# A change to a kernel

A Trainium2 kernel in raw Bass. Each change is traced through the code before it is run; then its result is given, and at the end why.

## The inputs

From the reference program:

~~~python
kernel_name = 'mk_adaln_ffn_d1_seqx_r4_045ed9'
_drawn_inputs = setup_inputs
def setup_inputs(seed: int=0):
    np.random.seed(seed)
    _w = jnp.asarray
    def _rec_inputs():
        import jax
        import jax.numpy as jnp
        _rk = jax.random.key(seed)
        x = -1.394e-06 + 0.9999 * jax.random.normal(jax.random.fold_in(_rk, 1), (64, 64, 512), jnp.float32)
        _lenS = 64 - jax.random.randint(jax.random.fold_in(_rk, 7), (64,), 0, max(1, 64 // 4) + 1, jnp.int32)
        _lenS2 = 64 - jax.random.randint(jax.random.fold_in(_rk, 8), (64,), 0, max(1, 64 // 4) + 1, jnp.int32)
        cond_2048 = -0.00499425 + 1.0058 * jax.random.normal(jax.random.fold_in(_rk, 11), (64, 512), jnp.float32)
        return (x, cond_2048)
    x, cond_2048 = _rec_inputs()
    def _L0_cond_setup():
        import jax, jax.numpy as jnp
        import numpy as np
        B, T, D = (16, 128, 512)
        key = jax.random.key(seed)
        k0, k1, k2, k3 = jax.random.split(key, 4)
        scale = 1.0 / np.sqrt(D)
        return {'initial_state': jax.random.normal(k0, (B, D), jnp.float32), 'inputs': jax.random.normal(k1, (B, T, D), jnp.float32), 'W_ih': jax.random.normal(k2, (D, 3 * D), jnp.float32) * scale, 'W_hh': jax.random.normal(k3, (D, 3 * D), jnp.float32) * scale, 'b_ih': jnp.zeros((3 * D,), jnp.float32), 'b_hh': jnp.zeros((3 * D,), jnp.float32)}
    _L0_cond_all = _L0_cond_setup()
    _L0_cond_in = {k: v for k, v in _L0_cond_all.items() if k in ('W_ih', 'W_hh', 'b_ih', 'b_hh')}
    del _L0_cond_all
    def _L0_ffn_setup():
        import jax, jax.numpy as jnp
        import numpy as np
        EPS = 1e-07
        def per_token_quant_int8(x, eps=EPS):
            absmax = jnp.max(jnp.abs(x), axis=-1, keepdims=True)
            scale = jnp.maximum(absmax, eps) / 127.0
            q = jnp.clip(jnp.round(x / scale), -128, 127).astype(jnp.int8)
            return (q, scale)
        key = jax.random.key(seed)
        k1, k2, k3, k4 = jax.random.split(key, 4)
        B, S, IN, OUT = (4, 1024, 512, 512)
        x = jax.random.normal(k1, (B, S, IN), dtype=jnp.float32)
        weight = jax.random.randint(k2, (OUT, IN), -127, 128, dtype=jnp.int32).astype(jnp.int8)
        w_scale = jax.random.uniform(k3, (OUT, 1), dtype=jnp.float32) * 0.01 + 0.0001
        bias = jax.random.normal(k4, (OUT,), dtype=jnp.float32)
        return {'x': x, 'weight': weight, 'w_scale': w_scale, 'bias': bias}
    _L0_ffn_all = _L0_ffn_setup()
    _L0_ffn_in = {k: v for k, v in _L0_ffn_all.items() if k in ('weight', 'w_scale', 'bias')}
    del _L0_ffn_all
    return {'x': x, 'cond_2048': cond_2048, 'L0_cond_W_ih': _L0_cond_in['W_ih'], 'L0_cond_W_hh': _L0_cond_in['W_hh'], 'L0_cond_b_ih': _L0_cond_in['b_ih'], 'L0_cond_b_hh': _L0_cond_in['b_hh'], 'L0_ffn_weight': _L0_ffn_in['weight'], 'L0_ffn_w_scale': _L0_ffn_in['w_scale'], 'L0_ffn_bias': _L0_ffn_in['bias']}
def setup_inputs(seed=0):
    import zlib
    import numpy as np
    out = dict(_drawn_inputs(seed))
    spreads = {'L0_cond_b_ih': (0.0, 0.1), 'L0_cond_b_hh': (0.0, 0.1)}
    factors = {}
    for name, (base, spread) in spreads.items():
        noise = np.random.default_rng([zlib.crc32(name.encode()), seed]).standard_normal(out[name].shape)
        drawn = base * np.exp(spread * noise) if base else spread * noise
        out[name] = jnp.asarray(drawn.astype(out[name].dtype))
    for name, factor in factors.items():
        out[name] = (out[name] * factor).astype(out[name].dtype)
    return out
~~~

## The kernel

This version passes the check below.

~~~python
from contextlib import ExitStack
import concourse.bass as bass
from concourse import mybir
def gru_int8_kernel(nc, x_cols, x, cond, W_ih, W_hh, b_ih, b_hh, weight_t, w_scale, ffn_bias, out):
    F32, F32R = mybir.dt.float32, mybir.dt.float32r
    BF16, F16 = mybir.dt.bfloat16, mybir.dt.float16
    I8, I32 = mybir.dt.int8, mybir.dt.int32
    ALU, ACT = mybir.AluOpType, mybir.ActivationFunctionType
    AXIS_X = mybir.AxisListType.X
    B, T, D = x.shape
    P = 128
    K = D // P
    HALF = D // 2
    G = 3 * D
    RZ = 2 * HALF
    PAIRS = T // 2
    BODY = 4
    TRIPS = T // BODY
    FILL = 2
    RING = BODY
    N0 = 2 * RZ
    EPS, QMAX = 1e-7, 127.0
    MAGIC = 1.5 * 2.0 ** 23
    ctx = ExitStack()
    with ctx:
        def sb(name, shape, dt=F32):
            return ctx.enter_context(nc.sbuf_tensor(name, shape, dt))
        def bank(name):
            return ctx.enter_context(nc.psum_tensor(name, [P, 512], F32))
        def sem(name):
            return ctx.enter_context(nc.semaphore(name))
        whh = sb("whh", [P, K, G])
        wih = sb("wih", [P, K, G])
        wih_hi = sb("wih_hi", [P, K, G], F32R)
        wih_lo = sb("wih_lo", [P, K, G], F32R)
        ffn_w8 = sb("ffn_w8", [P, K, D // 4], I32)
        ffn_w = sb("ffn_w", [P, K, D], BF16)
        bias_rows = sb("bias_rows", [1, 2, G])
        bias_hn = sb("bias_hn", [P, HALF])
        bias_rzn = sb("bias_rzn", [P, 3 * HALF])
        warm = sb("warm", [P, 4 * P], BF16)
        wscale_row = sb("wscale_row", [P, D])
        fbias_row = sb("fbias_row", [P, D])
        ident = sb("ident", [P, P])
        ones = sb("ones", [P, P])
        x_raw = sb("x_raw", [P, 2, K, P])
        x_hi = sb("x_hi", [P, 2, K, P], F32R)
        x_lo = sb("x_lo", [P, 2, K, P], F32R)
        gi = sb("gi", [P, 2, 2, 3 * HALF])
        h = sb("h", [P, 2, HALF])
        hT = sb("hT", [P, RING, K, B])
        rz = sb("rz", [P, RZ])
        omz = sb("omz", [P, HALF])
        zh = sb("zh", [P, HALF])
        absmax = sb("absmax", [P, 1])
        absmax_other = sb("absmax_other", [P, 1])
        scale = sb("scale", [P, 2, 1])
        inv = sb("inv", [P, 1])
        inv_wide = sb("inv_wide", [P, P])
        scaled = sb("scaled", [P, K, P])
        rounded = sb("rounded", [P, K, P])
        q = sb("q", [P, K, P], BF16)
        acc_scaled = sb("acc_scaled", [P, D])
        ffn16 = sb("ffn16", [P, D], F16)
        x_tok = sb("x_tok", [P, 2, D])
        y_tok = sb("y_tok", [P, 2, D])
        tail_acc = sb("tail_acc", [P, D])
        tail_ffn16 = sb("tail_ffn16", [P, D], F16)
        ps_rz, ps_n, ps_hT = bank("ps_rz"), bank("ps_n"), bank("ps_hT")
        ps_gi = [bank("ps_gi_rz0"), bank("ps_gi_rz1"), bank("ps_gi_n")]
        ps_tok, ps_ffn = bank("ps_tok"), bank("ps_ffn")
        gate = ps_n[:, HALF:]
        wih_loaded = [sem(f"wih_loaded{piece}") for piece in range(3 * K)]
        whh_loaded = [sem(f"whh_loaded{k}") for k in range(K)]
        biases_loaded, h0_loaded = sem("biases_loaded"), sem("h0_loaded")
        ffn_consts_loaded, w8_loaded = sem("ffn_consts_loaded"), sem("w8_loaded")
        zeroed, ident_ready, ones_ready = sem("zeroed"), sem("ident_ready"), sem("ones_ready")
        warm_ready, bias_rz_done, bias_n_done = sem("warm_ready"), sem("bias_rz_done"), sem("bias_n_done")
        biases_ready, ffn_w_ready = sem("biases_ready"), sem("ffn_w_ready")
        wih_hi_ready, wih_lo_ready = sem("wih_hi_ready"), sem("wih_lo_ready")
        x_loaded = [sem("x_loaded0"), sem("x_loaded1")]
        x_hi_ready, x_lo_ready = sem("x_hi_ready"), sem("x_lo_ready")
        gi_done = [sem(f"gi_done{i}") for i in range(3)]
        gi_used = [sem(f"gi_used{i}") for i in range(3)]
        rz_done, n_done = sem("rz_done"), sem("n_done")
        rz_pre_ready, rz_ready = sem("rz_pre_ready"), sem("rz_ready")
        hn_b_ready, r_hn_ready = sem("hn_b_ready"), sem("r_hn_ready")
        n_pre_ready, n_ready = sem("n_pre_ready"), sem("n_ready")
        omz_ready, zh_ready = sem("omz_ready"), sem("zh_ready")
        omz_n_ready, h_ready = sem("omz_n_ready"), sem("h_ready")
        hT_done, hT_ready = sem("hT_done"), sem("hT_ready")
        absmax_ready, absmax_other_ready = sem("absmax_ready"), sem("absmax_other_ready")
        scale_ready, inv_ready, inv_wide_ready = sem("scale_ready"), sem("inv_ready"), sem("inv_wide_ready")
        inv_cols_done, scaled_ready = sem("inv_cols_done"), sem("scaled_ready")
        rounded_ready, q_ready, ffn_done = sem("rounded_ready"), sem("q_ready"), sem("ffn_done")
        acc_scaled_ready, ffn16_ready, y_ready = sem("acc_scaled_ready"), sem("ffn16_ready"), sem("y_ready")
        tail_acc_ready, tail_ffn16_ready, tail_y_ready = sem("tail_acc_ready"), sem("tail_ffn16_ready"), sem("tail_y_ready")
        tail_ffn_done = [sem("tail_ffn_done0"), sem("tail_ffn_done1")]
        x_tok_loaded = [sem("x_tok_loaded0"), sem("x_tok_loaded1")]
        y_stored = [sem("y_stored0"), sem("y_stored1")]
        def wait(eng, semaphore, count):
            if not (isinstance(count, int) and count <= 0):
                eng.wait_ge(semaphore, count)
        LAST = PAIRS - 1
        WARM = 10
        def is_last(trip):
            return isinstance(trip, int) and trip == TRIPS - 1
        def is_pair(p):
            return not isinstance(p, int) or 0 <= p < PAIRS
        def steps(eng, body):
            for trip in range(FILL):
                body(trip)
            with eng.Fori(FILL, TRIPS - 1) as trip:
                body(trip)
            body(TRIPS - 1)
        x_steps = x.rearrange("b t d -> t b d")
        out_steps = out.rearrange("b t d -> t b d")
        def finish_y(eng, p, s):
            if is_pair(p):
                eng.wait_ge(acc_scaled_ready, p + 1)
                wait(eng, y_ready, p)
                eng.tensor_tensor(ffn16[:], acc_scaled[:], fbias_row[:], ALU.add).then_inc(ffn16_ready, 1)
                eng.wait_ge(ffn16_ready, p + 1)
                eng.wait_ge(x_tok_loaded[s], 16 * (p - s) + 32)
                wait(eng, y_stored[s], 16 * (p - s))
                eng.tensor_tensor(y_tok[:, s], x_tok[:, s], ffn16[:], ALU.add).then_inc(y_ready, 1)
        block = ctx.enter_context(nc.Block())
        @block.sync
        def _(sp):
            def load_x(p, s):
                if is_pair(p):
                    wait(sp, x_hi_ready, p - 1)
                    wait(sp, x_lo_ready, p - 1)
                    sp.dma_start(x_raw[:, s].rearrange("p k n -> p (k n)"),
                                 x_cols[bass.ds(p, 1)].rearrange("a p m -> (a p) m")
                                 ).then_inc(x_loaded[s], 16)
            def load_x_tok(p, s):
                if is_pair(p):
                    wait(sp, y_ready, p - 1)
                    for t2 in range(2):
                        sp.dma_start(x_tok[t2 * B:(t2 + 1) * B, s], x_steps[bass.ds(2 * p + t2, 1)]
                                     ).then_inc(x_tok_loaded[s], 16)
            def store_y(p, s):
                if is_pair(p):
                    sp.wait_ge(y_ready, p + 1)
                    for t2 in range(2):
                        sp.dma_start(out_steps[bass.ds(2 * p + t2, 1)], y_tok[t2 * B:(t2 + 1) * B, s]
                                     ).then_inc(y_stored[s], 16)
            load_x(0, 0)
            for piece in range(3 * K):
                k, cols = piece // 3, slice((piece % 3) * RZ, (piece % 3 + 1) * RZ)
                sp.dma_start(wih[:, k, cols], W_ih[k * P:(k + 1) * P, cols]).then_inc(wih_loaded[piece], 16)
                if piece == 0:
                    for v, vec in enumerate((b_ih, b_hh)):
                        sp.dma_start(bias_rows[:, v], vec.rearrange("(a n) -> a n", a=1)).then_inc(biases_loaded, 16)
            for half in range(2):
                sp.dma_start(h[half * B:(half + 1) * B, 0], cond[:, half * HALF:(half + 1) * HALF]
                             ).then_inc(h0_loaded, 16)
            load_x(1, 1)
            for j in range(2):
                for k in (j, 2 + j):
                    sp.dma_start(whh[:, k], W_hh[k * P:(k + 1) * P]).then_inc(whh_loaded[k], 16)
            sp.dma_start(ffn_w8[:], weight_t.rearrange("(k p) n -> p k n", p=P)).then_inc(w8_loaded, 16)
            sp.dma_start(wscale_row[:], w_scale.rearrange("n a -> a n").broadcast_to([P, D])
                         ).then_inc(ffn_consts_loaded, 16)
            sp.dma_start(fbias_row[:], ffn_bias.rearrange("(a n) -> a n", a=1).broadcast_to([P, D])
                         ).then_inc(ffn_consts_loaded, 16)
            def body(trip):
                for s in range(2):
                    pair = 2 * trip + s
                    load_x(pair + 2, s)
                    load_x_tok(pair - 1, 1 - s)
                    store_y(pair - 2, s)
            steps(sp, body)
            load_x_tok(LAST, 1)
            store_y(LAST - 1, 0)
            for side in range(2):
                cols = slice(side * HALF, (side + 1) * HALF)
                sp.wait_ge(tail_y_ready, side + 1)
                for t2 in range(2):
                    sp.dma_start(out_steps[T - 2 + t2, :, cols], y_tok[t2 * B:(t2 + 1) * B, 1, cols]
                                 ).then_inc(y_stored[1], 16)
            sp.wait_ge(y_stored[0], 32 * (PAIRS // 2))
            sp.wait_ge(y_stored[1], 32 * (PAIRS // 2) + 32)
        @block.gpsimd
        def _(pool):
            pool.memset(ident[:], 0.0).then_inc(zeroed, 1)
            pool.wait_ge(zeroed, 1)
            pool.affine_select(out=ident[:], in_=ident[:], compare_op=ALU.not_equal, fill=1.0, base=0,
                               pattern=[[-1, P]], channel_multiplier=1).then_inc(ident_ready, 1)
            def split_x_lo(p, s):
                if is_pair(p):
                    wait(pool, gi_done[2], p - 1)
                    pool.wait_ge(x_hi_ready, p + 1)
                    pool.tensor_tensor(x_lo[:, s], x_raw[:, s], x_hi[:, s].bitcast(F32), ALU.subtract
                                       ).then_inc(x_lo_ready, 1)
            for p in range(2):
                split_x_lo(p, p)
            pool.wait_ge(h0_loaded, 32)
            pool.wait_ge(ffn_consts_loaded, 32)
            def body(trip):
                for s in range(BODY):
                    t = BODY * trip + s
                    pair, ps = 2 * trip + s // 2, s // 2
                    wait(pool, h_ready, t)
                    pool.wait_ge(rz_ready, t + 1)
                    pool.tensor_tensor(zh[:], rz[:, HALF:RZ], h[:, s % 2], ALU.mult).then_inc(zh_ready, 1)
                    pool.tensor_scalar(omz[:], rz[:, HALF:RZ], -1.0, 1.0, ALU.mult, ALU.add
                                       ).then_inc(omz_ready, 1)
                    if s % 2 == 0:
                        split_x_lo(pair + 2, ps)
                    else:
                        finish_y(pool, pair - 2, ps)
            steps(pool, body)
            finish_y(pool, LAST - 1, 0)
        @block.scalar
        def _(act):
            def split_x_hi(p, s):
                if is_pair(p):
                    wait(act, gi_done[2], p - 1)
                    act.wait_ge(x_loaded[s], 8 * (p - s) + 16)
                    act.activation(x_hi[:, s], x_raw[:, s], ACT.Copy).then_inc(x_hi_ready, 1)
            def copy_hT(t_next, slot):
                act.wait_ge(hT_done, t_next + 1)
                act.activation(hT[:, slot].rearrange("p k b -> p (k b)"), ps_hT[:, 0:2 * P], ACT.Copy
                               ).then_inc(hT_ready, 1)
            split_x_hi(0, 0)
            for piece in range(3 * K):
                k, cols = piece // 3, slice((piece % 3) * RZ, (piece % 3 + 1) * RZ)
                act.wait_ge(wih_loaded[piece], 16)
                act.activation(wih_hi[:, k, cols], wih[:, k, cols], ACT.Copy).then_inc(wih_hi_ready, 1)
            split_x_hi(1, 1)
            copy_hT(0, 0)
            def body(trip):
                for s in range(BODY):
                    t = BODY * trip + s
                    pair = 2 * trip + s // 2
                    act.wait_ge(rz_pre_ready, t + 1)
                    act.activation(rz[:], ps_rz[:], ACT.Sigmoid).then_inc(rz_ready, 1)
                    act.wait_ge(n_pre_ready, t + 1)
                    act.activation(gate, gate, ACT.Tanh).then_inc(n_ready, 1)
                    if s % 2 == 0:
                        wait(act, scaled_ready, pair - 1)
                    copy_hT(t + 1, (s + 1) % RING)
                    if s % 2 == 0:
                        split_x_hi(pair + 2, s // 2)
            steps(act, body)
        @block.vector
        def _(dve):
            dve.memset(warm[:], 0.0).then_inc(warm_ready, 1)
            dve.memset(ones[:], 1.0).then_inc(ones_ready, 1)
            for piece in range(3 * K):
                k, cols = piece // 3, slice((piece % 3) * RZ, (piece % 3 + 1) * RZ)
                dve.wait_ge(wih_hi_ready, piece + 1)
                dve.tensor_tensor(wih_lo[:, k, cols], wih[:, k, cols], wih_hi[:, k, cols].bitcast(F32), ALU.subtract
                                  ).then_inc(wih_lo_ready, 1)
                if piece == 2:
                    dve.wait_ge(bias_rz_done, 1)
                    dve.tensor_copy(bias_rzn[:, 0:RZ], ps_rz[:])
                    dve.wait_ge(bias_n_done, 1)
                    dve.tensor_copy(bias_rzn[:, RZ:], ps_n[:, 0:HALF])
                    dve.tensor_copy(bias_hn[:], ps_n[:, HALF:]).then_inc(biases_ready, 1)
            dve.wait_ge(biases_ready, 1)
            def take_gi(p, ps, i):
                if not is_pair(p):
                    return
                dve.wait_ge(gi_done[i], p + 1)
                for t2 in range(2):
                    tok = slice(t2 * B, (t2 + 1) * B)
                    for half in ((i,) if i < 2 else (0, 1)):
                        rows = slice(half * B, (half + 1) * B)
                        cols = slice(0, RZ) if i < 2 else slice(RZ, 3 * HALF)
                        src = ps_gi[i][tok, 0:RZ] if i < 2 else ps_gi[i][tok, half * HALF:(half + 1) * HALF]
                        last = dve.tensor_tensor(gi[rows, ps, t2, cols], src, bias_rzn[rows, cols], ALU.add)
                last.then_inc(gi_used[i], 1)
            def row_max(u, buf, t2, ps):
                if not isinstance(u, int) or u >= 0:
                    own, other = slice(t2 * B, (t2 + 1) * B), slice((1 - t2) * B, (2 - t2) * B)
                    dve.wait_ge(h_ready, u + 1)
                    dve.tensor_reduce(absmax[:], h[:, buf], AXIS_X, ALU.max, apply_absolute_value=True
                                      ).then_inc(absmax_ready, 1)
                    dve.wait_ge(absmax_ready, u + 1)
                    dve.tensor_scalar(absmax_other[own], absmax[other], EPS, None, ALU.max
                                      ).then_inc(absmax_other_ready, 1)
                    dve.wait_ge(absmax_other_ready, u + 1)
                    dve.tensor_scalar(scale[own, ps], absmax[own], absmax_other[own], 1.0 / QMAX, ALU.max, ALU.mult
                                      ).then_inc(scale_ready, 1)
            def invert(p, ps, rows, u, nth):
                if is_pair(p):
                    dve.wait_ge(scale_ready, u + 1)
                    dve.reciprocal(inv[rows], scale[rows, ps]).then_inc(inv_ready, 1)
                    dve.wait_ge(inv_ready, nth + 1)
                    wait(dve, inv_cols_done, nth)
                    dve.tensor_scalar(inv_wide[rows], ones[rows], inv[rows], None, ALU.mult
                                      ).then_inc(inv_wide_ready, 1)
            def quantize_last(t2, nth, cols, slot):
                tok = slice(t2 * B, (t2 + 1) * B)
                dve.wait_ge(inv_cols_done, nth + 1)
                if t2 == 1:
                    dve.wait_ge(hT_ready, T + 1)
                dve.wait_ge(rounded_ready, nth)
                dve.tensor_tensor(scaled[:, :, tok], hT[:, slot],
                                  cols[:, tok].rearrange("p (a b) -> p a b", a=1).broadcast_to([P, K, B]), ALU.mult
                                  ).then_inc(scaled_ready, 1)
                dve.wait_ge(scaled_ready, nth + 1)
                dve.tensor_scalar(rounded[:, :, tok], scaled[:, :, tok], MAGIC, MAGIC + 127.0, ALU.add, ALU.min
                                  ).then_inc(rounded_ready, 1)
                dve.wait_ge(rounded_ready, nth + 1)
                dve.wait_ge(ffn_done, LAST)
                dve.tensor_scalar(q[:, :, tok], rounded[:, :, tok], MAGIC - 128.0, MAGIC, ALU.max, ALU.subtract
                                  ).then_inc(q_ready, 1)
            def quantize(p, ps):
                if is_pair(p):
                    slots = (1, 2) if ps == 0 else (3, 0)
                    dve.wait_ge(inv_cols_done, p + 1)
                    wait(dve, rounded_ready, p)
                    for t2 in range(2):
                        tok = slice(t2 * B, (t2 + 1) * B)
                        last = dve.tensor_tensor(scaled[:, :, tok], hT[:, slots[t2]],
                                                 ps_tok[:, tok].rearrange("p (a b) -> p a b", a=1
                                                                          ).broadcast_to([P, K, B]), ALU.mult)
                    last.then_inc(scaled_ready, 1)
                    dve.wait_ge(scaled_ready, p + 1)
                    dve.tensor_scalar(rounded[:], scaled[:], MAGIC, MAGIC + 127.0, ALU.add, ALU.min
                                      ).then_inc(rounded_ready, 1)
                    dve.wait_ge(rounded_ready, p + 1)
                    wait(dve, ffn_done, p)
                    dve.tensor_scalar(q[:], rounded[:], MAGIC - 128.0, MAGIC, ALU.max, ALU.subtract
                                      ).then_inc(q_ready, 1)
            def scale_acc(p, ps):
                if is_pair(p):
                    dve.wait_ge(ffn_done, p + 1)
                    wait(dve, ffn16_ready, p)
                    dve.scalar_tensor_tensor(acc_scaled[:], ps_ffn[:], scale[:, ps], wscale_row[:],
                                             ALU.mult, ALU.mult).then_inc(acc_scaled_ready, 1)
            for i in range(3):
                take_gi(0, 0, i)
            dve.wait_ge(w8_loaded, 16)
            dve.tensor_copy(ffn_w[:].rearrange("p k n -> p (k n)"),
                            ffn_w8[:].rearrange("p k n -> p (k n)").bitcast(I8)).then_inc(ffn_w_ready, 1)
            dve.wait_ge(ffn_consts_loaded, 32)
            def body(trip):
                for s in range(BODY):
                    t = BODY * trip + s
                    pair, ps, t2 = 2 * trip + s // 2, s // 2, s % 2
                    if t2 == 0:
                        take_gi(pair + 1, 1 - ps, 0)
                        quantize(pair - 2, ps)
                    else:
                        take_gi(pair + 1, 1 - ps, 1)
                        take_gi(pair + 1, 1 - ps, 2)
                        scale_acc(pair - 2, ps)
                        if is_last(trip) and s == BODY - 1:
                            quantize(LAST - 1, 0)
                    dve.wait_ge(rz_done, t + 1)
                    dve.wait_ge(gi_used[0], pair + 1)
                    dve.wait_ge(gi_used[1], pair + 1)
                    dve.tensor_tensor(ps_rz[:], ps_rz[:], gi[:, ps, t2, 0:RZ], ALU.add
                                      ).then_inc(rz_pre_ready, 1)
                    row_max(t - 1, s % 2, 1 - t2, 1 - ps if t2 == 0 else ps)
                    dve.wait_ge(n_done, t + 1)
                    dve.tensor_tensor(gate, ps_n[:, 0:HALF], bias_hn[:], ALU.add
                                      ).then_inc(hn_b_ready, 1)
                    dve.wait_ge(hn_b_ready, t + 1)
                    dve.wait_ge(rz_ready, t + 1)
                    dve.tensor_tensor(gate, gate, rz[:, 0:HALF], ALU.mult).then_inc(r_hn_ready, 1)
                    dve.wait_ge(r_hn_ready, t + 1)
                    dve.wait_ge(gi_used[2], pair + 1)
                    dve.tensor_tensor(gate, gate, gi[:, ps, t2, RZ:], ALU.add
                                      ).then_inc(n_pre_ready, 1)
                    if t2 == 0:
                        invert(pair - 1, 1 - ps, slice(0, P), t - 1, pair - 1)
                    elif is_last(trip) and s == BODY - 1:
                        invert(LAST, 1, slice(0, B), T - 2, LAST)
                    dve.wait_ge(n_ready, t + 1)
                    dve.wait_ge(omz_ready, t + 1)
                    dve.tensor_tensor(gate, gate, omz[:], ALU.mult).then_inc(omz_n_ready, 1)
                    dve.wait_ge(omz_n_ready, t + 1)
                    dve.wait_ge(zh_ready, t + 1)
                    dve.tensor_tensor(h[:, (s + 1) % 2], gate, zh[:], ALU.add).then_inc(h_ready, 1)
            steps(dve, body)
            row_max(T - 1, 0, 1, 1)
            invert(LAST, 1, slice(B, P), T - 1, LAST + 1)
            quantize_last(0, LAST, ps_tok, 3)
            quantize_last(1, LAST + 1, ps_gi[0], 0)
            scale_acc(LAST - 1, 0)
            dve.wait_ge(x_tok_loaded[1], 16 * (LAST - 1) + 32)
            dve.wait_ge(y_stored[1], 16 * (LAST - 1))
            for side, acc in enumerate((ps_rz, ps_n)):
                cols = slice(side * HALF, (side + 1) * HALF)
                dve.wait_ge(tail_ffn_done[side], 1)
                dve.scalar_tensor_tensor(tail_acc[:, cols], acc[:, 0:HALF], scale[:, 1], wscale_row[:, cols],
                                         ALU.mult, ALU.mult).then_inc(tail_acc_ready, 1)
                dve.wait_ge(tail_acc_ready, side + 1)
                dve.tensor_tensor(tail_ffn16[:, cols], tail_acc[:, cols], fbias_row[:, cols], ALU.add
                                  ).then_inc(tail_ffn16_ready, 1)
                dve.wait_ge(tail_ffn16_ready, side + 1)
                dve.tensor_tensor(y_tok[:, 1, cols], x_tok[:, 1, cols], tail_ffn16[:, cols], ALU.add
                                  ).then_inc(tail_y_ready, 1)
        @block.tensor
        def _(pe):
            PARTS = ((x_hi, wih_hi), (x_lo, wih_hi), (x_hi, wih_lo))
            def gi_matmuls(p, ps, i, k_range):
                if not is_pair(p):
                    return
                if k_range[0] == 0:
                    wait(pe, gi_used[i], p)
                    pe.wait_ge(x_lo_ready, p + 1)
                cols = slice(i * RZ, (i + 1) * RZ)
                for k in k_range:
                    for part, (xs, ws) in enumerate(PARTS):
                        last = pe.matmul(ps_gi[i][:], xs[:, ps, k], ws[:, k, cols],
                                         start=(k == 0 and part == 0), stop=(k == K - 1 and part == 2))
                if k_range[-1] == K - 1:
                    last.then_inc(gi_done[i], 1)
            def transpose_h(t_next, buf):
                for j in range(2):
                    last = pe.transpose(ps_hT[:, j * P:(j + 1) * P], h[:, buf, j * P:(j + 1) * P], ident[:])
                last.then_inc(hT_done, 1)
            chunks = [(j, half, 2 * half + j) for j in range(2) for half in range(2)]
            def h_products(slot, first):
                for i, (j, kh, k) in enumerate(chunks):
                    if first:
                        pe.wait_ge(whh_loaded[k], 16)
                    for half in range(2):
                        last = pe.matmul(ps_rz[half * B:(half + 1) * B, :], hT[:, slot, 2 * j + kh],
                                         whh[:, k, half * RZ:(half + 1) * RZ], start=(i == 0), stop=(i == K - 1))
                last.then_inc(rz_done, 1)
                for i, (j, kh, k) in enumerate(chunks):
                    for half in range(2):
                        last = pe.matmul(ps_n[half * B:(half + 1) * B, 0:HALF], hT[:, slot, 2 * j + kh],
                                         whh[:, k, N0 + half * HALF:N0 + (half + 1) * HALF],
                                         start=(i == 0), stop=(i == K - 1))
                last.then_inc(n_done, 1)
            def transpose_inv(p, nth, cols):
                if is_pair(p):
                    pe.wait_ge(inv_wide_ready, nth + 1)
                    pe.transpose(cols[:, 0:P], inv_wide[:], ident[:]).then_inc(inv_cols_done, 1)
            def ffn_products(p):
                if is_pair(p):
                    pe.wait_ge(q_ready, p + 1)
                    wait(pe, acc_scaled_ready, p)
                    for i, (j, kh, k) in enumerate(chunks):
                        last = pe.matmul(ps_ffn[:], q[:, 2 * j + kh], ffn_w[:, k], start=(i == 0), stop=(i == K - 1))
                    last.then_inc(ffn_done, 1)
            def first_gi(piece, part):
                k, i = piece // 3, piece % 3
                xs, ws = PARTS[part]
                last = pe.matmul(ps_gi[i][:], xs[:, 0, k], ws[:, k, i * RZ:(i + 1) * RZ],
                                 start=(k == 0 and part == 0), stop=(k == K - 1 and part == 2))
                if k == K - 1 and part == 2:
                    last.then_inc(gi_done[i], 1)
            pe.wait_ge(warm_ready, 1)
            for _ in range(WARM):
                pe.matmul(ps_ffn[:], warm[:, 0:P], warm[:], start=True, stop=True)
            pe.wait_ge(ones_ready, 1)
            pe.wait_ge(biases_loaded, 32)
            vecs = [bias_rows[:, v].rearrange("p (g h c) -> p g h c", g=3, h=2) for v in range(2)]
            for v in range(2):
                for half in range(2):
                    last = pe.matmul(ps_rz[half * B:(half + 1) * B, :], ones[0:1, 0:B], vecs[v][:, 0:2, half],
                                     start=(v == 0), stop=(v == 1))
            last.then_inc(bias_rz_done, 1)
            for v in range(2):
                for half in range(2):
                    last = pe.matmul(ps_n[half * B:(half + 1) * B, v * HALF:(v + 1) * HALF], ones[0:1, 0:B],
                                     vecs[v][:, 2, half], start=True, stop=True)
            last.then_inc(bias_n_done, 1)
            for piece in range(3 * K):
                pe.wait_ge(wih_hi_ready, piece + 1)
                first_gi(piece, 0)
                if piece == 0:
                    pe.wait_ge(x_lo_ready, 1)
                first_gi(piece, 1)
                if piece > 0:
                    pe.wait_ge(wih_lo_ready, piece)
                    first_gi(piece - 1, 2)
            pe.wait_ge(wih_lo_ready, 3 * K)
            first_gi(3 * K - 1, 2)
            pe.wait_ge(ident_ready, 1)
            pe.wait_ge(h0_loaded, 32)
            transpose_h(0, 0)
            gi_matmuls(1, 1, 0, range(K))
            gi_matmuls(1, 1, 1, range(K - 1))
            def body(trip):
                for s in range(BODY):
                    t = BODY * trip + s
                    pair, ps, t2 = 2 * trip + s // 2, s // 2, s % 2
                    pe.wait_ge(hT_ready, t + 1)
                    if isinstance(t, int) and t == 0:
                        pe.wait_ge(biases_ready, 1)
                    h_products(s, isinstance(t, int) and t == 0)
                    if t2 == 0:
                        gi_matmuls(pair + 1, 1 - ps, 1, range(K - 1, K))
                        ffn_products(pair - 2)
                        gi_matmuls(pair + 1, 1 - ps, 2, range(K - 1))
                        if is_last(trip) and s == BODY - 2:
                            transpose_inv(LAST - 1, LAST - 1, ps_tok)
                    else:
                        if is_last(trip) and s == BODY - 1:
                            ffn_products(LAST - 1)
                            transpose_inv(LAST, LAST, ps_tok)
                        else:
                            transpose_inv(pair - 1, pair - 1, ps_tok)
                        gi_matmuls(pair + 2, ps, 0, range(K))
                        gi_matmuls(pair + 2, ps, 1, range(K - 2))
                    pe.wait_ge(h_ready, t + 1)
                    transpose_h(t + 1, (s + 1) % 2)
                    if t2 == 0:
                        gi_matmuls(pair + 1, 1 - ps, 2, range(K - 1, K))
                    else:
                        gi_matmuls(pair + 2, ps, 1, range(K - 2, K - 1))
            steps(pe, body)
            transpose_inv(LAST, LAST + 1, ps_gi[0])
            pe.wait_ge(q_ready, LAST + 2)
            for side, acc in enumerate((ps_rz, ps_n)):
                for i, (j, kh, k) in enumerate(chunks):
                    last = pe.matmul(acc[:, 0:HALF], q[:, 2 * j + kh], ffn_w[:, k, side * HALF:(side + 1) * HALF],
                                     start=(i == 0), stop=(i == K - 1))
                last.then_inc(tail_ffn_done[side], 1)
def kernel(x, cond_2048, L0_cond_W_ih, L0_cond_W_hh, L0_cond_b_ih, L0_cond_b_hh,
           L0_ffn_weight, L0_ffn_w_scale, L0_ffn_bias):
    import numpy as np
    import concourse.bacc as bacc
    from concourse.bass_utils import run_bass_kernel_spmd
    b, t, d = x.shape
    x_cols = np.ascontiguousarray(
        np.asarray(x).reshape(b, t // 2, 2, d // 128, 128).transpose(1, 4, 3, 2, 0)).reshape(t // 2, 128, -1)
    weight_t = np.ascontiguousarray(np.asarray(L0_ffn_weight).T).view(np.int32)
    def gate_columns(w):
        g = np.asarray(w).reshape(d, 3, 2, d // 2)
        return np.concatenate([g[:, :2, 0].reshape(d, d), g[:, :2, 1].reshape(d, d), g[:, 2].reshape(d, d)], axis=1)
    arrays = {
        "x_cols": x_cols, "x": np.asarray(x), "cond": np.asarray(cond_2048),
        "W_ih": gate_columns(L0_cond_W_ih), "W_hh": gate_columns(L0_cond_W_hh),
        "b_ih": np.asarray(L0_cond_b_ih), "b_hh": np.asarray(L0_cond_b_hh),
        "weight_t": weight_t,
        "w_scale": np.asarray(L0_ffn_w_scale), "ffn_bias": np.asarray(L0_ffn_bias),
    }
    nc = bacc.Bacc("TRN2", target_bir_lowering=False, num_devices=1)
    args = [nc.dram_tensor(n, a.shape, mybir.dt.from_np(a.dtype), kind="ExternalInput").ap()
            for n, a in arrays.items()]
    out = nc.dram_tensor("out", x.shape, mybir.dt.float32, kind="ExternalOutput").ap()
    gru_int8_kernel(nc, *args, out)
    r = run_bass_kernel_spmd(nc, [arrays], core_ids=[0])
    return r.results[0]["out"]
~~~

## The check

Each version is built for the chip and then run in the instruction-level simulator with its race detector on. The run must end, and the outputs must be finite and agree with the reference within bounds. A version can fail by a data race, a semaphore race, a deadlock, NaN or inf, wrong values, a read of memory that it has not written, or a refusal by the build. The simulator fills memory that was never written with NaN and refuses most reads of bytes that still belong to an earlier tile.

## Change 1, to the kernel above

~~~diff
--- before.py
+++ after.py
@@ -35,9 +35,9 @@
         wih_lo = sb("wih_lo", [P, K, G], F32R)
         ffn_w8 = sb("ffn_w8", [P, K, D // 4], I32)
         ffn_w = sb("ffn_w", [P, K, D], BF16)
-        bias_rows = sb("bias_rows", [1, 2, G])
-        bias_hn = sb("bias_hn", [P, HALF])
         bias_rzn = sb("bias_rzn", [P, 3 * HALF])
+        bias_hh = sb("bias_hh", [P, 3 * HALF])
+        bias_hn = bias_hh[:, RZ:]
         warm = sb("warm", [P, 4 * P], BF16)
         wscale_row = sb("wscale_row", [P, D])
         fbias_row = sb("fbias_row", [P, D])
@@ -69,13 +69,18 @@
         ps_rz, ps_n, ps_hT = bank("ps_rz"), bank("ps_n"), bank("ps_hT")
         ps_gi = [bank("ps_gi_rz0"), bank("ps_gi_rz1"), bank("ps_gi_n")]
         ps_tok, ps_ffn = bank("ps_tok"), bank("ps_ffn")
+        def gi_bank(p, i):
+            if isinstance(p, int) and p == 1 and i < 2:
+                return (ps_ffn, ps_tok)[i]
+            return ps_gi[i]
         gate = ps_n[:, HALF:]
         wih_loaded = [sem(f"wih_loaded{piece}") for piece in range(3 * K)]
-        whh_loaded = [sem(f"whh_loaded{k}") for k in range(K)]
+        whh_rz_loaded = [sem(f"whh_rz_loaded{k}") for k in range(K)]
+        whh_n_loaded = [sem(f"whh_n_loaded{k}") for k in range(K)]
         biases_loaded, h0_loaded = sem("biases_loaded"), sem("h0_loaded")
         ffn_consts_loaded, w8_loaded = sem("ffn_consts_loaded"), sem("w8_loaded")
-        zeroed, ident_ready, ones_ready = sem("zeroed"), sem("ident_ready"), sem("ones_ready")
-        warm_ready, bias_rz_done, bias_n_done = sem("warm_ready"), sem("bias_rz_done"), sem("bias_n_done")
+        zeroed, ident_ready = sem("zeroed"), sem("ident_ready")
+        warm_ready, x0_lo_ready = sem("warm_ready"), sem("x0_lo_ready")
         biases_ready, ffn_w_ready = sem("biases_ready"), sem("ffn_w_ready")
         wih_hi_ready, wih_lo_ready = sem("wih_hi_ready"), sem("wih_lo_ready")
         x_loaded = [sem("x_loaded0"), sem("x_loaded1")]
@@ -102,7 +107,7 @@
             if not (isinstance(count, int) and count <= 0):
                 eng.wait_ge(semaphore, count)
         LAST = PAIRS - 1
-        WARM = 10
+        WARM = 9
         def is_last(trip):
             return isinstance(trip, int) and trip == TRIPS - 1
         def is_pair(p):
@@ -130,7 +135,10 @@
             def load_x(p, s):
                 if is_pair(p):
                     wait(sp, x_hi_ready, p - 1)
-                    wait(sp, x_lo_ready, p - 1)
+                    if isinstance(p, int) and p == 2:
+                        sp.wait_ge(x0_lo_ready, 1)
+                    else:
+                        wait(sp, x_lo_ready, p - 2)
                     sp.dma_start(x_raw[:, s].rearrange("p k n -> p (k n)"),
                                  x_cols[bass.ds(p, 1)].rearrange("a p m -> (a p) m")
                                  ).then_inc(x_loaded[s], 16)
@@ -147,19 +155,26 @@
                         sp.dma_start(out_steps[bass.ds(2 * p + t2, 1)], y_tok[t2 * B:(t2 + 1) * B, s]
                                      ).then_inc(y_stored[s], 16)
             load_x(0, 0)
-            for piece in range(3 * K):
+            for piece in range(1, 3 * K):
                 k, cols = piece // 3, slice((piece % 3) * RZ, (piece % 3 + 1) * RZ)
                 sp.dma_start(wih[:, k, cols], W_ih[k * P:(k + 1) * P, cols]).then_inc(wih_loaded[piece], 16)
-                if piece == 0:
-                    for v, vec in enumerate((b_ih, b_hh)):
-                        sp.dma_start(bias_rows[:, v], vec.rearrange("(a n) -> a n", a=1)).then_inc(biases_loaded, 16)
+                if piece == 7:
+                    load_x(1, 1)
             for half in range(2):
                 sp.dma_start(h[half * B:(half + 1) * B, 0], cond[:, half * HALF:(half + 1) * HALF]
                              ).then_inc(h0_loaded, 16)
-            load_x(1, 1)
+            for vec, tile in ((b_ih, bias_rzn), (b_hh, bias_hh)):
+                gates = vec.rearrange("(a g h c) -> h a g c", a=1, g=3, h=2)
+                for half in range(2):
+                    sp.dma_start(tile[half * B:(half + 1) * B].rearrange("p (g c) -> p g c", g=3),
+                                 gates[half].broadcast_to([B, 3, HALF])).then_inc(biases_loaded, 16)
             for j in range(2):
                 for k in (j, 2 + j):
-                    sp.dma_start(whh[:, k], W_hh[k * P:(k + 1) * P]).then_inc(whh_loaded[k], 16)
+                    sp.dma_start(whh[:, k, 0:N0], W_hh[k * P:(k + 1) * P, 0:N0]).then_inc(whh_rz_loaded[k], 16)
+            for j in range(2):
+                for k in (j, 2 + j):
+                    sp.dma_start(whh[:, k, N0:], W_hh[k * P:(k + 1) * P, N0:]).then_inc(whh_n_loaded[k], 16)
+            load_x(2, 0)
             sp.dma_start(ffn_w8[:], weight_t.rearrange("(k p) n -> p k n", p=P)).then_inc(w8_loaded, 16)
             sp.dma_start(wscale_row[:], w_scale.rearrange("n a -> a n").broadcast_to([P, D])
                          ).then_inc(ffn_consts_loaded, 16)
@@ -168,7 +183,8 @@
             def body(trip):
                 for s in range(2):
                     pair = 2 * trip + s
-                    load_x(pair + 2, s)
+                    if not (isinstance(trip, int) and pair == 0):
+                        load_x(pair + 2, s)
                     load_x_tok(pair - 1, 1 - s)
                     store_y(pair - 2, s)
             steps(sp, body)
@@ -194,8 +210,10 @@
                     pool.wait_ge(x_hi_ready, p + 1)
                     pool.tensor_tensor(x_lo[:, s], x_raw[:, s], x_hi[:, s].bitcast(F32), ALU.subtract
                                        ).then_inc(x_lo_ready, 1)
-            for p in range(2):
-                split_x_lo(p, p)
+            split_x_lo(1, 1)
+            pool.wait_ge(biases_loaded, 64)
+            pool.tensor_tensor(bias_rzn[:, 0:RZ], bias_rzn[:, 0:RZ], bias_hh[:, 0:RZ], ALU.add
+                               ).then_inc(biases_ready, 1)
             pool.wait_ge(h0_loaded, 32)
             pool.wait_ge(ffn_consts_loaded, 32)
             def body(trip):
@@ -224,12 +242,14 @@
                 act.wait_ge(hT_done, t_next + 1)
                 act.activation(hT[:, slot].rearrange("p k b -> p (k b)"), ps_hT[:, 0:2 * P], ACT.Copy
                                ).then_inc(hT_ready, 1)
+            act.dma_start(wih[:, 0, 0:RZ], W_ih[0:P, 0:RZ]).then_inc(wih_loaded[0], 16)
             split_x_hi(0, 0)
             for piece in range(3 * K):
                 k, cols = piece // 3, slice((piece % 3) * RZ, (piece % 3 + 1) * RZ)
                 act.wait_ge(wih_loaded[piece], 16)
                 act.activation(wih_hi[:, k, cols], wih[:, k, cols], ACT.Copy).then_inc(wih_hi_ready, 1)
-            split_x_hi(1, 1)
+                if piece == 8:
+                    split_x_hi(1, 1)
             copy_hT(0, 0)
             def body(trip):
                 for s in range(BODY):
@@ -237,29 +257,28 @@
                     pair = 2 * trip + s // 2
                     act.wait_ge(rz_pre_ready, t + 1)
                     act.activation(rz[:], ps_rz[:], ACT.Sigmoid).then_inc(rz_ready, 1)
+                    if isinstance(t, int) and t == 0:
+                        split_x_hi(2, 0)
                     act.wait_ge(n_pre_ready, t + 1)
                     act.activation(gate, gate, ACT.Tanh).then_inc(n_ready, 1)
                     if s % 2 == 0:
                         wait(act, scaled_ready, pair - 1)
                     copy_hT(t + 1, (s + 1) % RING)
-                    if s % 2 == 0:
+                    if s % 2 == 0 and not (isinstance(t, int) and t == 0):
                         split_x_hi(pair + 2, s // 2)
             steps(act, body)
         @block.vector
         def _(dve):
-            dve.memset(warm[:], 0.0).then_inc(warm_ready, 1)
-            dve.memset(ones[:], 1.0).then_inc(ones_ready, 1)
+            dve.memset(warm[:], 1.0).then_inc(warm_ready, 1)
+            dve.memset(ones[:], 1.0)
+            dve.wait_ge(x_hi_ready, 1)
+            dve.tensor_tensor(x_lo[:, 0], x_raw[:, 0], x_hi[:, 0].bitcast(F32), ALU.subtract
+                              ).then_inc(x0_lo_ready, 1)
             for piece in range(3 * K):
                 k, cols = piece // 3, slice((piece % 3) * RZ, (piece % 3 + 1) * RZ)
                 dve.wait_ge(wih_hi_ready, piece + 1)
                 dve.tensor_tensor(wih_lo[:, k, cols], wih[:, k, cols], wih_hi[:, k, cols].bitcast(F32), ALU.subtract
                                   ).then_inc(wih_lo_ready, 1)
-                if piece == 2:
-                    dve.wait_ge(bias_rz_done, 1)
-                    dve.tensor_copy(bias_rzn[:, 0:RZ], ps_rz[:])
-                    dve.wait_ge(bias_n_done, 1)
-                    dve.tensor_copy(bias_rzn[:, RZ:], ps_n[:, 0:HALF])
-                    dve.tensor_copy(bias_hn[:], ps_n[:, HALF:]).then_inc(biases_ready, 1)
             dve.wait_ge(biases_ready, 1)
             def take_gi(p, ps, i):
                 if not is_pair(p):
@@ -270,7 +289,7 @@
                     for half in ((i,) if i < 2 else (0, 1)):
                         rows = slice(half * B, (half + 1) * B)
                         cols = slice(0, RZ) if i < 2 else slice(RZ, 3 * HALF)
-                        src = ps_gi[i][tok, 0:RZ] if i < 2 else ps_gi[i][tok, half * HALF:(half + 1) * HALF]
+                        src = gi_bank(p, i)[tok, 0:RZ] if i < 2 else gi_bank(p, i)[tok, half * HALF:(half + 1) * HALF]
                         last = dve.tensor_tensor(gi[rows, ps, t2, cols], src, bias_rzn[rows, cols], ALU.add)
                 last.then_inc(gi_used[i], 1)
             def row_max(u, buf, t2, ps):
@@ -333,12 +352,8 @@
                     wait(dve, ffn16_ready, p)
                     dve.scalar_tensor_tensor(acc_scaled[:], ps_ffn[:], scale[:, ps], wscale_row[:],
                                              ALU.mult, ALU.mult).then_inc(acc_scaled_ready, 1)
-            for i in range(3):
+            for i in (2, 0, 1):
                 take_gi(0, 0, i)
-            dve.wait_ge(w8_loaded, 16)
-            dve.tensor_copy(ffn_w[:].rearrange("p k n -> p (k n)"),
-                            ffn_w8[:].rearrange("p k n -> p (k n)").bitcast(I8)).then_inc(ffn_w_ready, 1)
-            dve.wait_ge(ffn_consts_loaded, 32)
             def body(trip):
                 for s in range(BODY):
                     t = BODY * trip + s
@@ -378,6 +393,11 @@
                     dve.wait_ge(omz_n_ready, t + 1)
                     dve.wait_ge(zh_ready, t + 1)
                     dve.tensor_tensor(h[:, (s + 1) % 2], gate, zh[:], ALU.add).then_inc(h_ready, 1)
+                    if isinstance(t, int) and t == 0:
+                        dve.wait_ge(w8_loaded, 16)
+                        dve.tensor_copy(ffn_w[:].rearrange("p k n -> p (k n)"),
+                                        ffn_w8[:].rearrange("p k n -> p (k n)").bitcast(I8)).then_inc(ffn_w_ready, 1)
+                        dve.wait_ge(ffn_consts_loaded, 32)
             steps(dve, body)
             row_max(T - 1, 0, 1, 1)
             invert(LAST, 1, slice(B, P), T - 1, LAST + 1)
@@ -404,12 +424,13 @@
                 if not is_pair(p):
                     return
                 if k_range[0] == 0:
-                    wait(pe, gi_used[i], p)
-                    pe.wait_ge(x_lo_ready, p + 1)
+                    if gi_bank(p, i) is ps_gi[i]:
+                        wait(pe, gi_used[i], p)
+                    pe.wait_ge(x_lo_ready, p)
                 cols = slice(i * RZ, (i + 1) * RZ)
                 for k in k_range:
                     for part, (xs, ws) in enumerate(PARTS):
-                        last = pe.matmul(ps_gi[i][:], xs[:, ps, k], ws[:, k, cols],
+                        last = pe.matmul(gi_bank(p, i)[:], xs[:, ps, k], ws[:, k, cols],
                                          start=(k == 0 and part == 0), stop=(k == K - 1 and part == 2))
                 if k_range[-1] == K - 1:
                     last.then_inc(gi_done[i], 1)
@@ -421,12 +442,14 @@
             def h_products(slot, first):
                 for i, (j, kh, k) in enumerate(chunks):
                     if first:
-                        pe.wait_ge(whh_loaded[k], 16)
+                        pe.wait_ge(whh_rz_loaded[k], 16)
                     for half in range(2):
                         last = pe.matmul(ps_rz[half * B:(half + 1) * B, :], hT[:, slot, 2 * j + kh],
                                          whh[:, k, half * RZ:(half + 1) * RZ], start=(i == 0), stop=(i == K - 1))
                 last.then_inc(rz_done, 1)
                 for i, (j, kh, k) in enumerate(chunks):
+                    if first:
+                        pe.wait_ge(whh_n_loaded[k], 16)
                     for half in range(2):
                         last = pe.matmul(ps_n[half * B:(half + 1) * B, 0:HALF], hT[:, slot, 2 * j + kh],
                                          whh[:, k, N0 + half * HALF:N0 + (half + 1) * HALF],
@@ -453,24 +476,11 @@
             pe.wait_ge(warm_ready, 1)
             for _ in range(WARM):
                 pe.matmul(ps_ffn[:], warm[:, 0:P], warm[:], start=True, stop=True)
-            pe.wait_ge(ones_ready, 1)
-            pe.wait_ge(biases_loaded, 32)
-            vecs = [bias_rows[:, v].rearrange("p (g h c) -> p g h c", g=3, h=2) for v in range(2)]
-            for v in range(2):
-                for half in range(2):
-                    last = pe.matmul(ps_rz[half * B:(half + 1) * B, :], ones[0:1, 0:B], vecs[v][:, 0:2, half],
-                                     start=(v == 0), stop=(v == 1))
-            last.then_inc(bias_rz_done, 1)
-            for v in range(2):
-                for half in range(2):
-                    last = pe.matmul(ps_n[half * B:(half + 1) * B, v * HALF:(v + 1) * HALF], ones[0:1, 0:B],
-                                     vecs[v][:, 2, half], start=True, stop=True)
-            last.then_inc(bias_n_done, 1)
             for piece in range(3 * K):
                 pe.wait_ge(wih_hi_ready, piece + 1)
                 first_gi(piece, 0)
                 if piece == 0:
-                    pe.wait_ge(x_lo_ready, 1)
+                    pe.wait_ge(x0_lo_ready, 1)
                 first_gi(piece, 1)
                 if piece > 0:
                     pe.wait_ge(wih_lo_ready, piece)
@@ -481,16 +491,21 @@
             pe.wait_ge(h0_loaded, 32)
             transpose_h(0, 0)
             gi_matmuls(1, 1, 0, range(K))
-            gi_matmuls(1, 1, 1, range(K - 1))
+            gi_matmuls(1, 1, 1, range(K))
+            gi_matmuls(1, 1, 2, range(1))
             def body(trip):
                 for s in range(BODY):
                     t = BODY * trip + s
                     pair, ps, t2 = 2 * trip + s // 2, s // 2, s % 2
                     pe.wait_ge(hT_ready, t + 1)
+                    h_products(s, isinstance(t, int) and t == 0)
                     if isinstance(t, int) and t == 0:
-                        pe.wait_ge(biases_ready, 1)
-                    h_products(s, isinstance(t, int) and t == 0)
-                    if t2 == 0:
+                        gi_matmuls(1, 1, 2, range(1, K))
+                        gi_matmuls(2, 0, 0, range(1))
+                    elif isinstance(t, int) and t == 1:
+                        gi_matmuls(2, 0, 0, range(2, K))
+                        gi_matmuls(2, 0, 1, range(K - 2))
+                    elif t2 == 0:
                         gi_matmuls(pair + 1, 1 - ps, 1, range(K - 1, K))
                         ffn_products(pair - 2)
                         gi_matmuls(pair + 1, 1 - ps, 2, range(K - 1))
@@ -506,7 +521,9 @@
                         gi_matmuls(pair + 2, ps, 1, range(K - 2))
                     pe.wait_ge(h_ready, t + 1)
                     transpose_h(t + 1, (s + 1) % 2)
-                    if t2 == 0:
+                    if isinstance(t, int) and t == 0:
+                        gi_matmuls(2, 0, 0, range(1, 2))
+                    elif t2 == 0:
                         gi_matmuls(pair + 1, 1 - ps, 2, range(K - 1, K))
                     else:
                         gi_matmuls(pair + 2, ps, 1, range(K - 2, K - 1))
~~~

### Trace

1. Hunks in order.
 - SBUF: `bias_rows` is removed, `bias_hh` [P, 768] is added, and `bias_hn` becomes a view of it.
 - PSUM: `gi_bank` sends pair 1, i=0 to `ps_ffn` and i=1 to `ps_tok`.
 - Semaphores: `whh_loaded` splits into rz and n lists, `x0_lo_ready` is new, and `ones_ready` and the two bias ones go. WARM becomes 9.
 - SP: new wait counts in `load_x`. Piece 0 leaves, and `load_x(1,1)` and `load_x(2,0)` move. Biases load by broadcast DMA, and W_hh loads in two parts.
 - Pool: `split_x_lo(0)` goes and a bias add comes.
 - ACT: issues the piece 0 DMA. `split_x_hi(1)` and `(2)` move.
 - DVE: takes x_lo of pair 0, drops the PSUM bias copies, reorders `take_gi`, and moves the `ffn_w` copy to after t=0.
 - PE: new counts and bank, bias matmuls gone, and a new placement of gi pieces for pairs 1 and 2.

2. Space and semaphores. `bias_rows` took 12288 B and `bias_hn` 1024 B per partition, and `bias_hh` takes 3072 B, so SBUF shrinks. Semaphores grow by two (+4 +1 −3), to roughly a hundred of 256 on the core, of which some are reserved. All eight banks stay as they were.

3. Does the renumbered `x_lo_ready` fit everywhere? Pool now increments it first for pair 1, so after pair p its value is p. PE waits `x_lo_ready, p`, which matches; for p=31 the value is 31. `load_x(p)` needs pair p-2 finished. For p=2 it waits `x0_lo_ready, 1`, for p=3 it waits 1, for p=4 it waits 2, and a symbolic p=10 waits 8. Each count names the pair whose `x_raw` slot is replaced, and `x_hi_ready, p-1` still covers ACT's read.

4. Is any x load duplicated or lost? The prelude loads 0, 1 and 2. Trip 0 skips pair 0 and loads 3; trip 1 loads 4 and 5. `split_x_hi(2,0)` waits `x_loaded[0]` >= 8*2+16 = 32, the sum of two DMAs. The second is issued only after `x_hi_ready` >= 1, which itself followed the full 16. The two never share the count in flight.

5. x_lo of pair 0 on DVE: it waits `x_hi_ready, 1`, and ACT had waited for the load. PE waits `x0_lo_ready, 1` before `first_gi(piece, 1)`. Pool rewrites slot 0 for pair 2 after `gi_done[2]` >= 1. That increment is on the last matmul of piece 11, after every read of pair 0. ACT's rewrite of `x_hi[:, 0]` uses the same wait, and DVE's read of x_hi is behind it through PE's wait. The F32R output form is the one DVE already uses for `wih_lo`.

6. Who orders `memset(ones)` with the later read in `invert`, now that it has no increment? The Trainium skill's VectorE page warns that a same-engine read-after-write is not safe by drain alone. The memset precedes the x0 subtraction and the `wih_lo` instructions in DVE's strict FIFO. PE waits on `wih_lo_ready` and raises `gi_done`, and DVE waits `gi_done` before `invert`. That chain, with many DVE instructions between, reaches the read at t=2.

7. Bias layout. A vector of 1536 is split as g=3, h=2, c=256, and `gates[half]` is [1, 3, 256], broadcast to [64, 3, 256]. Columns 0:512 get r and z of that half and 512:768 get n, the same as the old matmul over `vecs`. Four DMAs of 16 give 64, which Pool awaits in full. Pool adds rz in place in SBUF (no PSUM operand), and `biases_ready` precedes every DVE read, including `bias_hn` through Pool's wait. The n columns stay separate: b_ih in `bias_rzn`, b_hh in `bias_hn`. Source repetition in a DMA is allowed.

8. The removed `pe.wait_ge(biases_ready, 1)` guarded DVE reads of `ps_rz` and `ps_n`, and those reads are gone too. At t=0 `h_products` opens both with start=True. `gate` is written by DVE before it is read there.

9. W_hh parts: columns 0:1024 are awaited in the rz loop and 1024: in the n loop, per k, when `first`. Nothing else reads `whh` earlier.

10. Borrowed banks. `ps_ffn` holds warm output, then pair 1's i=0 begins with start=True on the same engine. DVE reads it in `take_gi(1, 1, 0)` at t=0. The next writer is `ffn_products(0)` at t=4, after `q_ready` >= 1, a later DVE instruction. `ps_tok` is read by `take_gi(1, 1, 1)` at t=1. The next writer is `transpose_inv(0)` at t=3, after `inv_wide_ready` >= 1, made by DVE at t=2. Trips 0 and 1 are Python integers, so PE and DVE pick the same bank; symbolic pairs start at 2·2+1 = 5 or above.

11. PE pieces for pairs 1 and 2.
 - Pair 1: i=0 all k, i=1 all k, i=2 k=0 in the prelude, then i=2 k=1..3 at t=0.
 - Pair 2: i=0 k=0 at t=0, k=1 after the transpose, k=2,3 at t=1. i=1 has k=0,1 at t=1, k=2 after that transpose, and k=3 at t=2, followed by i=2.
 Each k appears once. `gi_done` rises once each, on k=3. From t=2 the old order resumes.

12. Can t=0 lock up? PE waits `gi_used[0]` >= 2 and `x_lo_ready` >= 2 before transposing h. The first comes from DVE's `take_gi(1, 1, 0)`, which needs `gi_done[0]` >= 2 from the prelude. The second needs Pool after `rz_ready` >= 1 and `x_hi_ready` >= 3. ACT makes the latter right after the sigmoid, needing `gi_done[2]` >= 1 and the early load. The sigmoid needs `rz_done`, issued before PE's wait. Pool's earlier waits (64, 32, 32) depend on SP, whose only added stop is `load_x(2, 0)` on pair 0's splits. No cycle forms.

13. At t=1 PE waits `gi_used[1]` >= 2, which DVE gives after `h_ready` 1. DVE's `take_gi(1,1,2)` needs `gi_done[2]` >= 2, issued at t=0. PE's prelude wait `gi_used[2]` >= 1 needs `biases_ready`, which needs x_hi of pair 1 at ACT piece 8; that rests only on DMAs.

14. The `ffn_w` copy now follows t=0. Its first reader, `ffn_products(0)`, is behind `q_ready` from a later DVE instruction. `wscale_row` is first read at t=5, after DVE's wait on 32. The piece 0 DMA on ACT has its own semaphore.

15. Weighing: nothing found fails. The riskiest new access is pair 1's gi in `ps_ffn` and `ps_tok`, closed by `pe.wait_ge(q_ready, p + 1)` and `pe.wait_ge(inv_wide_ready, nth + 1)`. The unsignalled `ones` memset is second, closed by the `gi_done` chain. The forecast is a pass.

Verdict before the run: it passes the check (chance of passing: 90 in 100).

### Result

The version passed the check. It also gave the right result on a Trainium2 chip.

## Why change 1 passed

A near version deadlocked:

~~~text
DeadlockException: Deadlock detected!
simulate(): machine quiescent with 42 timeline(s) still parked — deadlock:
  core 0 I-1408: parked on SemWait { wait: SyncWait { sync_type: semaphore, id: 135, ant_name: Some("x_lo_ready"), wait_mode: sem_ge_imm, wait_value: Some(2), wait_reg: None }, receive_overhead_ns: 29 }
  core 0 I-232: parked on SemWait { wait: SyncWait { sync_type: semaphore, id: 134, ant_name: Some("x_hi_ready"), wait_mode: sem_ge_imm, wait_value: Some(3), wait_reg: None }, receive_overhead_ns: 35 }
  core 0 I-427: parked on SemWait { wait: SyncWait { sync_type: semaphore, id: 154, ant_name: Some("hT_done"), wait_mode: sem_ge_imm, wait_v
~~~

From that version to this one:

~~~diff
--- before.py
+++ after.py
@@ -258,4 +258,6 @@
                     act.wait_ge(rz_pre_ready, t + 1)
                     act.activation(rz[:], ps_rz[:], ACT.Sigmoid).then_inc(rz_ready, 1)
+                    if isinstance(t, int) and t == 0:
+                        split_x_hi(2, 0)
                     act.wait_ge(n_pre_ready, t + 1)
                     act.activation(gate, gate, ACT.Tanh).then_inc(n_ready, 1)
@@ -263,5 +265,5 @@
                         wait(act, scaled_ready, pair - 1)
                     copy_hT(t + 1, (s + 1) % RING)
-                    if s % 2 == 0:
+                    if s % 2 == 0 and not (isinstance(t, int) and t == 0):
                         split_x_hi(pair + 2, s // 2)
             steps(act, body)
~~~

The riskiest place is step t = 0. There PE runs `gi_matmuls(2, 0, 0, range(1))` before `transpose_h(1, 1)`. With p = 2 it waits `x_lo_ready` >= 2. Pool gives that only after `x_hi_ready` >= 3, which is pair 2's `split_x_hi(2, 0)` on ACT. The call stands right after the sigmoid and before `copy_hT(1, 1)`. The sigmoid needs only `rz_done`, raised before PE's wait, and DVE's add, so the chain ends.

The near version left that split after `copy_hT(t + 1, ...)`, as the unchanged `if s % 2 == 0` did. Its message shows the ring:
- I-1408 is parked on `x_lo_ready` >= 2, the value PE asks for.
- I-232 is parked on `x_hi_ready` >= 3, the value Pool asks for.
- I-427 is parked on `hT_done`, the wait inside `copy_hT`. The value is cut off, so it is likely the one for t_next = 1.

PE has to pass its wait before it can transpose and raise `hT_done`, so none moves. The rule comes from the code: each engine issues its waits in program order. The second hunk's `not (isinstance(t, int) and t == 0)` keeps the split from running twice.

The trace in hindsight. Step 12 decided it. It names PE's `x_lo_ready` >= 2 ahead of the transpose, and closes it with the split that ACT makes "right after the sigmoid", which is the line the near version lacks. Step 2 is false in one number: "roughly a hundred of 256" semaphores. The changed kernel declares 78, and the conclusion holds. The counts recomputed in steps 3, 4, 10, 11 and 13 agree with the code. The result settles the doubts over the borrowed banks, the unsignalled `ones` memset and the bias layout for this check. The chip run gave the right result as well. Step 15 ranks the borrowed banks as the riskiest access, while the near version shows the order on ACT at t = 0 was at least as easy to break. No step rested on left-out lines.

To carry over. When matmuls that need a later pair's inputs are moved ahead of a transpose, follow the wait back through each producing engine, and check that none of them first waits in its own order for that transpose.
